# A change to a kernel

A Trainium2 kernel in Tile for eight cores. Each change is traced through the code before it is run; then its result is given, and at the end why.

## The inputs

From the reference program:

~~~python
kernel_name = 'mk_adaln_d1_jaxref_r4_1663d6'
~~~

The reference program's inputs, by name, type and shape, before any split over the cores:

~~~text
L0_attn_hidden_states: bfloat16 [2, 2048, 512]
L0_attn_in_proj_w: bfloat16 [2048, 512]
L0_attn_conv_w: bfloat16 [1024, 1, 4]
L0_attn_conv_b: bfloat16 [1024]
L0_attn_x_proj_w: bfloat16 [160, 1024]
L0_attn_dt_proj_w: bfloat16 [1024, 128]
L0_attn_dt_proj_b: bfloat16 [1024]
L0_attn_A_log: bfloat16 [1024, 16]
L0_attn_D: bfloat16 [1024]
L0_attn_out_proj_w: bfloat16 [512, 1024]
L0_ffn_factors: bfloat16 [8, 512, 512]
L0_ffn_bias: bfloat16 [512]
L0_c: bfloat16 [2, 512]
L0_wmod: bfloat16 [512, 3072]
~~~

## The kernel

This version passes the check below.

~~~python
from contextlib import ExitStack
import numpy as np
import concourse.bass as bass
from concourse import mybir
BF = mybir.dt.bfloat16
F32 = mybir.dt.float32
AF = mybir.ActivationFunctionType
ALU = mybir.AluOpType
GROUPS = [list(range(8))]
W8 = ("core_a", "core_b", "hbm")
P = 128
NST = 16
EPS = 1e-5
NCH = 4
TC = 512
H = 256
NG = NCH * NST
WARM = 5
def input_shard_spec():
    return {
        "L0_attn_hidden_states": ("core_a", None, None),
        "L0_attn_x_proj_w": (None, W8),
        "L0_attn_dt_proj_w": (W8, None),
        "L0_attn_dt_proj_b": (W8,),
        "L0_attn_A_log": (W8, None),
        "L0_attn_D": (W8,),
        "L0_attn_out_proj_w": (None, W8),
        "L0_ffn_factors": (None, W8, None),
        "L0_wmod": (None, W8),
    }
def kernel(tc, ins, outs):
    nc = tc.nc
    x = ins["L0_attn_hidden_states"]
    out = outs[0]
    table_np = np.zeros((8, 4), np.float32)
    for r in range(8):
        table_np[r, r // 4] = 1.0
        table_np[r, 2] = 0.0 if r % 4 == 0 else 1.0
    table_dram = nc.inline_tensor(table_np, name="core_table")
    with ExitStack() as es:
        const = es.enter_context(tc.sbuf_pool(name="const", bufs=1))
        work = es.enter_context(tc.sbuf_pool(name="work", bufs=2))
        small = es.enter_context(tc.sbuf_pool(name="small", bufs=4))
        bcp = es.enter_context(tc.sbuf_pool(name="bcp", bufs=2))
        scp = es.enter_context(tc.sbuf_pool(name="scp", bufs=3))
        psm = es.enter_context(tc.psum_pool(name="psm", bufs=3))
        psb = es.enter_context(tc.psum_pool(name="psb", bufs=2))
        psy = es.enter_context(tc.psum_pool(name="psy", bufs=1))
        es.enter_context(tc.manual_schedule())
        open_colls = []
        ncoll = [0]
        def exchange(dst, src, **word):
            while open_colls:
                yield
            open_colls.append(1)
            ncoll[0] += 1
            with tc.collective(replica_groups=GROUPS, shared_outs=[dst], sems=1, stream=f"x{ncoll[0] % 4}") as cc:
                yield
                (recv,) = cc.sems
                inc = cc.remote_dma_broadcast_einops(dst, src, remote_sem=recv, **word)
                cc.wait_inc(recv, inc, acquire=[dst])
            open_colls.pop()
            yield
        def gather(dst, src, pat="R p f -> S p R f"):
            return exchange(dst, src, repeat=pat)
        def a2a(dst, src, pat="R p S f -> S p R f"):
            return exchange(dst, src, rearrange=pat)
        def run(g):
            for _ in g:
                pass
        zero1 = const.tile([P, 1], F32, name="zero1")
        nc.vector.memset(zero1[:], 0.0)
        warm = const.tile([P, 1], F32, name="warm")
        nc.scalar.activation(warm[:], zero1[:], AF.Silu)
        ones = const.tile([P, P], F32, name="ones")
        nc.gpsimd.memset(ones[:], 1.0)
        ident = const.tile([P, P], BF, name="ident")
        nc.gpsimd.affine_select(out=ident[:], in_=ones[:], pattern=[[1, P]], base=0, channel_multiplier=-1,
                                compare_op=ALU.is_equal, fill=0.0)
        cmod = const.tile([8, P], BF, name="cmod")
        nc.scalar.dma_start(out=cmod[:], in_=ins["L0_c"][:, :].rearrange("b (k p) -> (b k) p", p=P))
        wmod = bcp.tile([P, 4, 384], BF, name="wmod", tag="Ct")
        nc.sync.dma_start(out=wmod[:], in_=ins["L0_wmod"][:, :].rearrange("(k p) n -> p k n", p=P))
        convb = const.tile([8, P], BF, name="convb")
        nc.scalar.dma_start(out=convb[:], in_=ins["L0_attn_conv_b"][:].rearrange("(k p) -> k p", p=P))
        convw = const.tile([P, 8, 4], BF, name="convw")
        nc.scalar.dma_start(out=convw[:], in_=ins["L0_attn_conv_w"][:, :, :].rearrange("(k p) o t -> p k (o t)", p=P))
        winh = [bcp.tile([P, 4, 512], BF, name=f"winh{i}", tag="Bt") for i in range(2)]
        w_in = ins["L0_attn_in_proj_w"]
        def load_wh(i):
            nc.sync.dma_start(out=winh[i // 2][:, 2 * (i % 2):2 * (i % 2) + 2, :],
                              in_=w_in[i * 256:(i + 1) * 256, :].rearrange("(e p) h -> p e h", p=P))
        load_wh(0)
        pid = nc.sync.partition_id()
        q = pid % 4
        win = bcp.tile([P, 512], BF, name="win", tag="Ct")
        xr = [const.tile([P, 512], BF, name=f"xr{c}") for c in range(NCH)]
        def load_x(c):
            nc.sync.dma_start(out=xr[c][:], in_=x[0, bass.ds(q * P + c * TC, P), :])
        xh = const.tile([P, 512], BF, name="xh")
        nc.vector.memset(xh[:], 0.0)
        x4 = x[0].rearrange("(c t) h -> c t h", c=NCH)
        t0 = (q * P + 509) % 512
        nc.sync.dma_start(out=xh[0:3, :], in_=x4[0, bass.ds(t0, 3), :])
        nc.sync.dma_start(out=xh[3:12, :], in_=x4[bass.ds((q + 3) // 4, 3), bass.ds(t0, 3), :])
        load_x(0)
        tab = const.tile([P, 4], F32, name="tab")
        nc.sync.dma_start(out=tab[:], in_=table_dram[bass.ds(pid, 1), :].rearrange("a b -> (a b)").partition_broadcast(P))
        for i in range(1, 4):
            load_wh(i)
        wxp0 = const.tile([P, P], BF, name="wxp0")
        nc.sync.dma_start(out=wxp0[:], in_=ins["L0_attn_x_proj_w"][0:P, :])
        wxp1 = const.tile([32, P], BF, name="wxp1")
        nc.sync.dma_start(out=wxp1[:], in_=ins["L0_attn_x_proj_w"][P:160, :])
        nc.sync.dma_start(out=win[:], in_=w_in[bass.ds(pid * P + 1024, P), :])
        load_x(1)
        dtw = const.tile([P, P], BF, name="dtw")
        nc.sync.dma_start(out=dtw[:], in_=ins["L0_attn_dt_proj_w"][:, :])
        dtb = const.tile([1, P], BF, name="dtb")
        nc.sync.dma_start(out=dtb[:], in_=ins["L0_attn_dt_proj_b"][:].rearrange("(o p) -> o p", o=1))
        alog = const.tile([P, NST], BF, name="alog")
        nc.sync.dma_start(out=alog[:], in_=ins["L0_attn_A_log"][:, :])
        dvec = const.tile([P, 1], BF, name="dvec")
        nc.sync.dma_start(out=dvec[:], in_=ins["L0_attn_D"][:].rearrange("(p o) -> p o", o=1))
        load_x(2)
        load_x(3)
        wout = const.tile([P, 4, P], BF, name="wout")
        nc.sync.dma_start(out=wout[:], in_=ins["L0_attn_out_proj_w"][:, :].rearrange("(k p) e -> p k e", p=P))
        biasr = const.tile([1, 512], BF, name="biasr")
        nc.sync.dma_start(out=biasr[:], in_=ins["L0_ffn_bias"][:].rearrange("(o e) -> o e", o=1))
        epst = const.tile([P, 1], F32, name="epst")
        nc.gpsimd.memset(epst[:], EPS)
        nhalf = const.tile([P, 1], F32, name="nhalf")
        nc.gpsimd.memset(nhalf[:], -0.5)
        onesb = const.tile([16, P], BF, name="onesb")
        S = [const.tile([P, 4, 2, H + 2], BF, name=f"S{g}") for g in range(2)]
        for g in range(2):
            nc.gpsimd.memset(S[g][:, :, :, 0:1], 0.0)
        carry = const.tile([P, NST, 2, 1], BF, name="carry")
        nc.gpsimd.memset(carry[:], 0.0)
        nc.gpsimd.memset(onesb[:], 1.0)
        onesr = const.tile([1, TC], BF, name="onesr")
        nc.gpsimd.memset(onesr[:], 1.0)
        def ln_stats(src, rows, on_pool):
            st = small.tile([P, 6], F32, name="st")
            nc.vector.bn_stats(st[:rows], src)
            mvt = small.tile([P, 2], F32, name="mvt")
            nc.vector.bn_aggr(mvt[:rows], st[:rows])
            rs = small.tile([P, 1], F32, name="rs")
            if on_pool:
                ve = small.tile([P, 1], F32, name="ve")
                nc.gpsimd.tensor_tensor(out=ve[:rows], in0=mvt[:rows, 1:2], in1=epst[:rows], op=ALU.add)
                nc.gpsimd.tensor_tensor(out=rs[:rows], in0=ve[:rows], in1=nhalf[:rows], op=ALU.pow)
            else:
                lv = small.tile([P, 1], F32, name="ve")
                nc.scalar.activation(lv[:rows], mvt[:rows, 1:2], AF.Ln, bias=epst[:rows])
                nc.scalar.activation(rs[:rows], lv[:rows], AF.Exp, scale=-0.5)
            return mvt, rs
        def normalize(src, rows, dst, st):
            nc.vector.tensor_scalar(out=dst, in0=src, scalar1=st[0][:rows, 0:1], scalar2=st[1][:rows],
                                    op0=ALU.subtract, op1=ALU.mult)
        WT = [work.tile([P, 8, 512], BF, name=f"WT{a}", tag=f"WT{a}", bufs=1) for a in range(2)]
        wt_my = work.tile([P, 512], BF, name="wt_my", tag="xn0", bufs=1)
        mods = const.tile([P, 6], F32, name="mods")
        modall = const.tile([P, 8, 6], F32, name="modall")
        gmod = gather(modall[:], mods[:])
        next(gmod)
        def transpose_w(src, pool_, tag):
            tp = pool_.tile([P, 512], BF, name="tpw", tag=tag)
            for k in range(4):
                nc.tensor.transpose(tp[:, k * P:(k + 1) * P], src[:, k * P:(k + 1) * P], ident[:])
            return tp
        def make_wt(e):
            tp = transpose_w(winh[e // 4][:, e % 4, :], psy, "yp")
            if e % 2:
                nc.scalar.activation(WT[0][:, e, :], tp[:], AF.Copy)
            else:
                nc.vector.tensor_copy(WT[0][:, e, :], tp[:])
        ctp = psm.tile([P, 8], BF, name="ctp", tag="mm")
        nc.tensor.transpose(ctp[:], cmod[:], ident[0:8, 0:8])
        csil = const.tile([P, 8], BF, name="csil")
        nc.scalar.activation(csil[:], ctp[:], AF.Silu)
        cbp = psm.tile([P, 8], BF, name="cbp", tag="mm")
        nc.tensor.transpose(cbp[:], convb[:], ident[0:8, 0:8])
        cbt = const.tile([P, 8], F32, name="cbt")
        nc.vector.tensor_copy(cbt[:], cbp[:])
        modp = psm.tile([P, 3, 2], F32, name="modp", tag="mm")
        for j in range(3):
            for k in range(4):
                nc.tensor.matmul(modp[:, j, :], lhsT=wmod[:, k, j * P:(j + 1) * P],
                                 rhs=csil[:, k::4], start=(k == 0), stop=(k == 3))
        nc.vector.tensor_copy(mods[:], modp[:].rearrange("p j b -> p (j b)"))
        run(gmod)
        make_wt(0)
        make_wt(1)
        xn0 = work.tile([P, 512], BF, name="xn0", bufs=1, tag="xn1")
        mv0 = const.tile([P, 2, 2], F32, name="mv0")
        for i, src in enumerate((xh, xr[0])):
            st = small.tile([P, 6], F32, name="st")
            nc.vector.bn_stats(st[:], src[:])
            if i == 1:
                make_wt(2)
            nc.vector.bn_aggr(mv0[:, i, :], st[:])
        ve0 = const.tile([P, 2], F32, name="ve0")
        nc.gpsimd.tensor_tensor(out=ve0[:], in0=mv0[:, :, 1], in1=epst[:].to_broadcast([P, 2]), op=ALU.add)
        rs0 = const.tile([P, 2], F32, name="rs0")
        nc.gpsimd.tensor_tensor(out=rs0[:], in0=ve0[:], in1=nhalf[:].to_broadcast([P, 2]), op=ALU.pow)
        make_wt(3)
        convwf = const.tile([P, 32], F32, name="convwf")
        nc.vector.tensor_copy(convwf[:], convw[:].rearrange("p k t -> p (k t)"))
        cdiag = work.tile([P, 32, P], BF, name="cdiag", tag="OR", bufs=1)
        def conv_diag(i):
            if i % 4 < 2:
                nc.vector.tensor_scalar(out=cdiag[:, i, :], in0=ident[:], scalar1=convwf[:, i:i + 1], scalar2=None, op0=ALU.mult)
            elif i % 4 == 2:
                nc.scalar.activation(cdiag[:, i, :], ident[:], AF.Copy, scale=convwf[:, i:i + 1])
            else:
                nc.gpsimd.tensor_tensor(out=cdiag[:, i, :], in0=ident[:], in1=convwf[:, i:i + 1].to_broadcast([P, P]), op=ALU.mult)
        for i in range(4):
            conv_diag(i)
        make_wt(4)
        normalize(xr[0][:], P, xn0[:], (mv0[:, 1, :], rs0[:, 1:2]))
        normalize(xh[:], P, xh[:], (mv0[:, 0, :], rs0[:, 0:1]))
        tx = psm.tile([P, 4, P], BF, name="tx", tag="mm")
        for k in range(4):
            nc.tensor.transpose(tx[:, k, :], xn0[:, k * P:(k + 1) * P], ident[:])
        th = psm.tile([P, 4, 12], BF, name="th", tag="po", bufs=1)
        for k in range(4):
            nc.tensor.transpose(th[:, k, :], xh[0:12, k * P:(k + 1) * P], ident[0:12, 0:12])
        XPT = const.tile([P, 8, 160], BF, name="XPT")
        xp_my = const.tile([P, 160], BF, name="xp_my")
        mv3 = modall[:].rearrange("p r (j b) -> p (r j) b", b=2)
        mtmp = const.tile([P, 24], F32, name="mtmp")
        nc.vector.tensor_scalar(out=mtmp[:], in0=mv3[:, :, 0], scalar1=tab[:, 0:1], scalar2=None, op0=ALU.mult)
        m = const.tile([P, 24], F32, name="m")
        nc.vector.scalar_tensor_tensor(out=m[:], in0=mv3[:, :, 1], scalar=tab[:, 1:2], in1=mtmp[:], op0=ALU.mult, op1=ALU.add)
        ca1 = const.tile([P, 4], F32, name="ca1")
        nc.vector.tensor_scalar(out=ca1[:], in0=m[:, 4:8], scalar1=1.0, scalar2=None, op0=ALU.add)
        sa, sb = m[:, 0:4], m[:, 12:16]
        w = P + 3
        hTs = {(0,): const.tile([P, 4, 1, w], BF, name="hT0"),
               (1,): const.tile([P, 4, 1, w], BF, name="hT1"),
               (2,): const.tile([P, 4, 1, w], BF, name="hT2"),
               (3,): const.tile([P, 4, 1, w], BF, name="hT3")}
        thv = th[:].rearrange("p k (c f) -> p k c f", f=3)
        def modulate(eng_scalar, dst, src, k):
            if eng_scalar:
                nc.scalar.activation(dst, src, AF.Identity, scale=ca1[:, k:k + 1], bias=sa[:, k:k + 1])
            else:
                nc.vector.tensor_scalar(out=dst, in0=src, scalar1=ca1[:, k:k + 1], scalar2=sa[:, k:k + 1], op0=ALU.mult, op1=ALU.add)
        h0 = hTs[(0,)]
        for k in range(4):
            modulate(k % 2, h0[:, k, 0, 3:w], tx[:, k, :], k)
            modulate(not k % 2, h0[:, k, :, 0:3], thv[:, k, 0:1, :], k)
        nc.vector.tensor_scalar(out=h0[:, :, 0, 0:3], in0=h0[:, :, 0, 0:3], scalar1=tab[:, 2:3], scalar2=None, op0=ALU.mult)
        pwarm = psy.tile([P, TC], F32, name="pwarm", tag="yp")
        for _ in range(WARM):
            nc.tensor.matmul(pwarm[:], lhsT=ident[:], rhs=xr[0][:], start=True, stop=True)
        UA, GA, DL, BC = [None] * NCH, [None] * NCH, [None] * NCH, [None] * NCH
        def deint(ap):
            return ap.rearrange("p t (j two) -> p t two j", two=2)
        def par_out(ap):
            return ap.rearrange("p t (two j) -> p t two j", two=2)
        def inproj(chs, e, ):
            nt = len(chs)
            pp = psm.tile([P, nt, w], F32, name="ph", tag="mm")
            for k in range(4):
                nc.tensor.matmul(pp[:], lhsT=WT[0][:, e, k * P:(k + 1) * P], rhs=hTs[chs][:, k, :, :], start=(k == 0), stop=(k == 3))
            return pp
        def evac_h(chs, e, pp, dve):
            hp = work.tile([P, len(chs), w], BF, name=f"hp{len(chs)}", bufs=3)
            if dve:
                nc.vector.tensor_copy(hp[:], pp[:])
            else:
                nc.scalar.activation(hp[:], pp[:], AF.Copy)
            return hp
        def conv(chs, e, hp, pool_, tag):
            pc = pool_.tile([P, len(chs), P], F32, name="pc", tag=tag)
            for t in range(4):
                nc.tensor.matmul(pc[:], lhsT=cdiag[:, e * 4 + t, :], rhs=hp[:, :, t:t + P], start=(t == 0), stop=(t == 3))
            return pc
        def evac_u(u, e, pc, silu):
            nc.scalar.activation(par_out(u[:, e]), deint(pc[:]), AF.Silu if silu else AF.Identity, bias=cbt[:, e:e + 1])
        def send_tile(nt, name):
            return work.tile([P, 8, nt, P], BF, name=name, tag=f"ugs{nt}", bufs=3 - nt)
        def recv_tile(nt, name):
            return const.tile([P, 8, nt, P], BF, name=name)
        step = [-1]
        def short(shape, dt_, name):
            po_free = 0 <= step[0] < 38
            return psm.tile(shape, dt_, name=name, tag="po" if po_free else "mm", bufs=1 if po_free else 3)
        def fl(t):
            return t[:].rearrange("p r t f -> p r (t f)")
        def xproj(chs, u):
            nt = len(chs)
            dl = work.tile([P, nt * P], BF, name="dl", bufs=1)
            bc = work.tile([32, nt * P], BF, name="bc", bufs=1)
            pd = psm.tile([P, nt, P], F32, name="pd", tag="mm")
            for e in range(8):
                nc.tensor.matmul(pd[:], lhsT=XPT[:, e, 0:P], rhs=u[:, e], start=(e == 0), stop=(e == 7))
            pb = psm.tile([32, nt, P], F32, name="pb", tag="mm")
            for e in range(8):
                nc.tensor.matmul(pb[:], lhsT=XPT[:, e, P:160], rhs=u[:, e], start=(e == 0), stop=(e == 7))
            yield
            nc.scalar.activation(dl[:], pd[:].rearrange("p t f -> p (t f)"), AF.Copy)
            nc.scalar.activation(bc[:], pb[:].rearrange("p t f -> p (t f)"), AF.Copy)
            yield dl, bc
        def send_dl_bc(chs, dl, bc):
            nt = len(chs)
            DLt = recv_tile(nt, f"DL{chs[0]}")
            yield from gather(fl(DLt), dl[:])
            BCd = nc.dram_tensor(f"BC{chs[0]}", [32, nt * 2, 8, 64], BF)
            yield from gather(BCd[:, :, :, :], bc[:].rearrange("p (t j) -> p t j", j=64), "R p t j -> S p t R j")
            for t, c in enumerate(chs):
                DL[c] = DLt[:, :, t, :]
                BC[c] = BCd[:, 2 * t:2 * t + 2, :, :].rearrange("n t r j -> n t (r j)")
        def send_u(chs, u):
            Ut = recv_tile(len(chs), f"U{chs[0]}")
            yield from a2a(fl(Ut), fl(u))
            for t, c in enumerate(chs):
                UA[c] = Ut[:, :, t, :]
        def send_g(chs, gt):
            Gt = recv_tile(len(chs), f"G{chs[0]}")
            yield from a2a(fl(Gt), fl(gt))
            for t, c in enumerate(chs):
                GA[c] = Gt[:, :, t, :]
        def front_now(chs, u, raw, side):
            pps, pcs = {}, {}
            for e in range(2):
                pps[e] = inproj(chs, e)
            for e in range(9):
                if e < 8:
                    hp = evac_h(chs, e, pps.pop(e), raw or e % 2 == 0)
                    if e < 6:
                        pps[e + 2] = inproj(chs, e + 2)
                    side(e)
                    pcs[e] = conv(chs, e, hp, psb, "pb2")
                if e > 0:
                    pc = pcs.pop(e - 1)
                    evac_u(u, e - 1, pc, True)
        c0, c1 = (0,), (1,)
        sts, xns = {}, {}
        gG = gather(WT[1][:], wt_my[:])
        gX = gather(XPT[:], xp_my[:])
        def ln_late(c, e):
            if e == 0:
                sts[c] = ln_stats(xr[c][:], P, True)
            else:
                xns[c] = work.tile([P, 512], BF, name=f"xn{c}", tag=f"xn{c % 2}", bufs=1)
                normalize(xr[c][:], P, xns[c][:], sts[c])
        def side0(e):
            if e < 7:
                for i in range(4 * e + 4, 4 * e + 8):
                    conv_diag(i)
            if e < 3:
                make_wt(5 + e)
            if e == 3:
                side0.tpx = psy.tile([P, 160], BF, name="tpx", tag="yp")
                nc.tensor.transpose(side0.tpx[:, 0:P], wxp0[:], ident[:])
                nc.tensor.transpose(side0.tpx[:, P:160], wxp1[:], ident[0:32, 0:32])
            if e == 5:
                nc.vector.tensor_copy(xp_my[:], side0.tpx[:])
                run(gX)
                next(gG)
                side0.tp = transpose_w(win, psy, "yp")
            if e == 7:
                nc.vector.tensor_copy(wt_my[:], side0.tp[:])
                run(gG)
        u0 = send_tile(1, "u0")
        next(gX)
        front_now(c0, u0, False, side0)
        ln_late(1, 0)
        ln_late(1, 1)
        xg = xproj(c0, u0)
        next(xg)
        dl, bc = next(xg)
        run(send_dl_bc(c0, dl, bc))
        run(send_u(c0, u0))
        tx1 = psm.tile([P, 4, P], BF, name="tx", tag="mm")
        for k in range(4):
            nc.tensor.transpose(tx1[:, k, :], xns[1][:, k * P:(k + 1) * P], ident[:])
        modulate(0, hTs[c1][:, 0, :, 0:3], thv[:, 0, 1:2, :], 0)
        for k in range(4):
            if k:
                modulate(0, hTs[c1][:, k, :, 0:3], thv[:, k, 1:2, :], k)
            modulate(1, hTs[c1][:, k, 0, 3:w], tx1[:, k, :], k)
        nc.vector.tensor_scalar(out=m[:, 16:20], in0=m[:, 16:20], scalar1=1.0, scalar2=None, op0=ALU.add)
        cb1 = m[:, 16:20]
        gvs = {}
        for nm, i0 in (("ga", 8), ("gb", 20)):
            g_ = m[:, i0:i0 + 4]
            sg = const.tile([P, 4], F32, name=nm + "s")
            nc.vector.tensor_scalar(out=sg[:], in0=g_, scalar1=0.0, scalar2=2.0, op0=ALU.is_ge, op1=ALU.mult)
            ab = const.tile([P, 4], F32, name=nm + "a")
            nc.vector.scalar_tensor_tensor(out=ab[:], in0=g_, scalar=-1.0, in1=g_, op0=ALU.mult, op1=ALU.max)
            nc.vector.tensor_scalar(out=ab[:], in0=ab[:], scalar1=0.25, scalar2=None, op0=ALU.max)
            gv = const.tile([P, 4], F32, name=nm + "v")
            nc.vector.scalar_tensor_tensor(out=gv[:], in0=sg[:], scalar=-1.0, in1=ab[:], op0=ALU.add, op1=ALU.mult)
            gvs[nm] = gv
        aneg = const.tile([P, NST], F32, name="aneg")
        tp = psm.tile([P, P], BF, name="tpd", tag="mm")
        nc.tensor.transpose(tp[:], dtw[:], ident[:])
        dtwt = const.tile([P, P], BF, name="dtwt")
        nc.vector.tensor_copy(dtwt[:], tp[:])
        dvf = const.tile([P, 1], F32, name="dvf")
        nc.vector.tensor_copy(dvf[:], dvec[:])
        ddiag = const.tile([P, P], BF, name="ddiag")
        nc.vector.tensor_scalar(out=ddiag[:], in0=ident[:], scalar1=dvf[:], scalar2=None, op0=ALU.mult)
        def pview(ap):
            return ap.rearrange("p r (t j) -> p t r j", t=2)
        chunk = [dict() for _ in range(NCH)]
        def prep(c):
            d = chunk[c]
            while DL[c] is None:
                yield
            DLv = pview(DL[c])
            dt = work.tile([P, 2, TC], F32, name="dt")
            e1 = work.tile([P, 2, TC], F32, name="e1", bufs=1)
            def v_():
                pd = short([P, TC], F32, "pdt")
                nc.tensor.matmul(pd[:], lhsT=dtb[:], rhs=onesr[:], start=True, stop=False)
                nc.tensor.matmul(pd[:], lhsT=dtwt[:], rhs=DLv[:, v_.par], start=False, stop=True)
                return pd
            for v_.par in range(2):
                nc.scalar.activation(e1[:, v_.par, :], v_()[:], AF.Abs)
                yield
            if c > 0:
                nc.scalar.activation(e1[:], e1[:], AF.Exp, scale=-1.0)
                yield
                nc.scalar.activation(e1[:], e1[:], AF.Ln, bias=1.0)
                yield
                yield
            else:
                for par in range(2):
                    nc.scalar.activation(e1[:, par, :], e1[:, par, :], AF.Exp, scale=-1.0)
                    nc.scalar.activation(e1[:, par, :], e1[:, par, :], AF.Ln, bias=1.0)
            for v_.par in range(2):
                nc.vector.scalar_tensor_tensor(out=dt[:, v_.par, :], in0=v_()[:], scalar=0.0, in1=e1[:, v_.par, :], op0=ALU.max, op1=ALU.add)
                if c > 0:
                    yield
            dts = work.tile([P, TC], F32, name="dts")
            nc.vector.tensor_tensor(out=dts[:], in0=dt[:, 0, :], in1=dt[:, 1, :], op=ALU.add)
            while UA[c] is None:
                yield
            U = pview(UA[c])
            dtu = work.tile([P, 2, TC], BF, name="dtu")
            nc.vector.tensor_tensor(out=dtu[:].rearrange("p t (r j) -> p t r j", j=64), in0=dt[:].rearrange("p t (r j) -> p t r j", j=64), in1=U, op=ALU.mult)
            d.update(dt=dt, dts=dts, dtu=dtu, U=U)
            yield
        def side1(e):
            if e in (0, 1):
                ln_late(e + 2, 0)
            if e in (2, 3):
                ln_late(e, 1)
            if e >= 5:
                next(pg0)
        u1 = send_tile(1, "u1")
        pg0 = prep(0)
        front_now(c1, u1, True, side1)
        nc.scalar.preload_act_table_set("natural_log_exp_and_others")
        nc.scalar.activation(aneg[:], alog[:], AF.Exp)
        nc.vector.tensor_scalar(out=aneg[:], in0=aneg[:], scalar1=-1.0, scalar2=None, op0=ALU.mult)
        run(pg0)
        xg1 = xproj(c1, u1)
        next(xg1)
        for k in range(4):
            for c in (2, 3):
                modulate(0, hTs[(c,)][:, k, :, 0:3], thv[:, k, c:c + 1, :], k)
        def prep_q0(c):
            d = chunk[c]
            bs = small.tile([16, TC], BF, name="bs", bufs=1)
            nc.sync.dma_start(out=bs[:], in_=BC[c][0:16, 0, :])
            cs = small.tile([16, TC], BF, name="cs", bufs=1)
            nc.sync.dma_start(out=cs[:], in_=BC[c][16:32, 0, :])
            yield
            yield
            bcm = small.tile([16, TC], BF, name="bcm", bufs=1)
            nc.gpsimd.tensor_tensor(out=bcm[:], in0=bs[:], in1=cs[:], op=ALU.mult)
            pq = short([P, TC], F32, "pq")
            yield
            nc.tensor.matmul(pq[:], lhsT=onesb[:], rhs=bcm[:], start=True, stop=True)
            q0 = work.tile([P, TC], BF, name="q0")
            nc.scalar.activation(q0[:], pq[:], AF.Copy)
            yield
            nc.gpsimd.tensor_tensor(out=q0[:], in0=q0[:], in1=d["dtu"][:, 0, :], op=ALU.mult)
            d["q0"] = q0
            yield
        def silu_run(*tiles):
            for t_ in tiles:
                f = t_[:].rearrange("p e t f -> p (e t f)")
                nc.scalar.activation(f, f, AF.Silu)
            nc.scalar.preload_act_table_set("natural_log_exp_and_others")
        raw = [()]
        def front(chs):
            nt = len(chs)
            hT = hTs[chs]
            prev = None
            for k in range(5):
                cur = None
                if k < 4:
                    cur = psm.tile([P, nt, P], BF, name="tph", tag="mm")
                    for t, c in enumerate(chs):
                        nc.tensor.transpose(cur[:, t, :], xns[c][:, k * P:(k + 1) * P], ident[:])
                if k > 0:
                    modulate(1, hT[:, k - 1, :, 3:w], prev[:], k - 1)
                prev = cur
                yield
            u = send_tile(nt, f"u{chs[0]}")
            pps, hps, pcs = {}, {}, {}
            for e in range(10):
                if 1 <= e <= 8:
                    hps[e - 1] = evac_h(chs, e - 1, pps.pop(e - 1), False)
                if e >= 3:
                    evac_u(u, e - 3, pcs.pop(e - 3), False)
                if e < 8:
                    pps[e] = inproj(chs, e)
                if e >= 2:
                    pcs[e - 2] = conv(chs, e - 2, hps.pop(e - 2), psm, "mm")
                yield
            evac_u(u, 7, pcs.pop(7), False)
            yield
            silu_run(*raw[0], u)
            raw[0] = ()
            yield
            xg = xproj(chs, u)
            next(xg)
            yield
            yield
            dl, bc = next(xg)
            yield
            yield from send_dl_bc(chs, dl, bc)
            yield from send_u(chs, u)
        def send1():
            dl, bc = next(xg1)
            yield
            yield from send_dl_bc(c1, dl, bc)
            yield from send_u(c1, u1)
        def gates(chs):
            gt = send_tile(2, f"g{chs[0]}")
            prev = None
            for e in range(9):
                if e > 0:
                    nc.scalar.activation(par_out(gt[:, e - 1]), deint(prev[:]), AF.Copy)
                if e == 8:
                    break
                pp = prev = psm.tile([P, 2, P], F32, name="pg", tag="mm")
                for t, c in enumerate(chs):
                    for k in range(4):
                        nc.tensor.matmul(pp[:, t, :], lhsT=WT[1][:, e, k * P:(k + 1) * P], rhs=hTs[(c,)][:, k, 0, 3:w], start=(k == 0), stop=(k == 3))
                yield
            raw[0] = (gt,)
            while raw[0]:
                yield
            yield from send_g(chs, gt)
        wts = {}
        def out_prep():
            tp = short([P, 512], BF, "tpo")
            for k in range(4):
                nc.tensor.transpose(tp[:, k * P:(k + 1) * P], wout[:, k, :], ident[:])
            wo_my = work.tile([P, 512], BF, name="wo_my", tag="xn0", bufs=1)
            nc.scalar.activation(wo_my[:], tp[:], AF.Copy)
            WOF = const.tile([P, 12, 512], BF, name="WOF")
            WO, WF = WOF[:, 0:8], WOF[:, 8:12]
            yield from gather(WO, wo_my[:])
            wts.update(WO=WO, WF=WF)
            def gate_row(nm):
                gv = gvs[nm]
                dg = work.tile([P, 4, P], F32, name="dg", bufs=1)
                for k in range(4):
                    nc.gpsimd.tensor_tensor(out=dg[:, k, :], in0=ident[:], in1=gv[:, k:k + 1].to_broadcast([P, P]), op=ALU.mult)
                    if k % 2:
                        yield
                rp = short([P, 512], F32, "rp")
                for k in range(4):
                    nc.tensor.matmul(rp[:, k * P:(k + 1) * P], lhsT=ones[:], rhs=dg[:, k, :], start=True, stop=True)
                row = work.tile([P, 512], BF, name=nm + "row", bufs=1)
                nc.scalar.activation(row[:], rp[:], AF.Copy)
                yield row
            for row in gate_row("ga"):
                yield
            for e in range(8):
                nc.gpsimd.tensor_tensor(out=WO[:, e, :], in0=WO[:, e, :], in1=row[:], op=ALU.mult)
                yield
            fac = work.tile([64, 8, 512], BF, name="fac", tag="OR", bufs=1)
            nc.sync.dma_start(out=fac[:], in_=ins["L0_ffn_factors"][:, :, :].rearrange("r p e -> p r e"))
            for row in gate_row("gb"):
                yield
            pf = short([64, 512], F32, "pf")
            for r in range(8):
                nc.tensor.matmul(pf[:], lhsT=ident[0:64, 0:64], rhs=fac[:, r, :], start=(r == 0), stop=(r == 7))
            wf_my = work.tile([64, 512], BF, name="wf_my", tag="xn0", bufs=1)
            nc.scalar.activation(wf_my[:], pf[:], AF.Copy, scale=float(8 ** -0.5))
            WFd = nc.dram_tensor("WFd", [8, 64, 512], BF)
            yield from gather(WFd[:, :, :], wf_my[:], "R p f -> S R p f")
            yield
            nc.sync.dma_start(out=WF, in_=WFd[:, :, :].rearrange("(k t) p e -> (t p) k e", t=2))
            yield
            br = const.tile([1, 512], BF, name="br")
            nc.vector.tensor_tensor(out=br[:], in0=biasr[:], in1=row[0:1, :], op=ALU.mult)
            for k in range(4):
                nc.gpsimd.tensor_tensor(out=WF[:, k, :], in0=WF[:, k, :], in1=row[:], op=ALU.mult)
                yield
            wts.update(br=br)
        def send_y(c):
            YR = work.tile([P, 8, P], BF, name="YR")
            chunk[c]["YR"] = YR
            yield from a2a(YR[:], chunk[c]["ys"][:])
        def out_phase(c):
            YR = chunk[c]["YR"]
            last = c == NCH - 1
            po = psm.tile([P, 512], F32, name="po", tag="mm" if c == 1 else "po", bufs=3 if c == 1 else 1)
            nc.tensor.matmul(po[:], lhsT=ident[:], rhs=xr[c][:], start=True, stop=False)
            for e in range(8):
                nc.tensor.matmul(po[:], lhsT=YR[:, e, :], rhs=wts["WO"][:, e, :], start=False, stop=(e == 7))
            yield
            yield
            mvt, rs = ln_stats(po[:], P, True)
            nm = small.tile([P, 1], F32, name="nm")
            nc.gpsimd.tensor_tensor(out=nm[:], in0=mvt[:, 0:1], in1=rs[:], op=ALU.mult)
            nc.gpsimd.tensor_tensor(out=nm[:], in0=zero1[:], in1=nm[:], op=ALU.subtract)
            yield
            yield
            xn2 = work.tile([P, 512], BF, name="xn2", bufs=1)
            nc.scalar.activation(xn2[:], po[:], AF.Identity, scale=rs[:], bias=nm[:])
            yield
            yield
            h2 = work.tile([P, 4, P], BF, name="h2", bufs=1)
            tp = psm.tile([P, 4, P], BF, name="tp2", tag="mm")
            for k in range(4):
                nc.tensor.transpose(tp[:, k, :], xn2[:, k * P:(k + 1) * P], ident[:])
            for k in range(4):
                if last and k % 2:
                    nc.vector.tensor_scalar(out=h2[:, k, :], in0=tp[:, k, :], scalar1=cb1[:, k:k + 1], scalar2=sb[:, k:k + 1], op0=ALU.mult, op1=ALU.add)
                else:
                    nc.scalar.activation(h2[:, k, :], tp[:, k, :], AF.Identity, scale=cb1[:, k:k + 1], bias=sb[:, k:k + 1])
            yield
            nc.tensor.matmul(po[:], lhsT=onesb[0:1, :], rhs=wts["br"][:], start=False, stop=False, skip_group_check=True)
            for k in range(4):
                nc.tensor.matmul(po[:], lhsT=h2[:, k, :], rhs=wts["WF"][:, k, :], start=False, stop=(k == 3), skip_group_check=True)
            yield
            ot = work.tile([P, 512], BF, name="ot", bufs=1)
            if last:
                nc.vector.tensor_copy(ot[:, 0:H], po[:, 0:H])
                nc.scalar.activation(ot[:, H:TC], po[:, H:TC], AF.Copy)
            else:
                nc.scalar.activation(ot[:], po[:], AF.Copy)
            OR = work.tile([P, 8, 512], BF, name="OR", tag=("OR", "WT0", "WT1", "OR")[c], bufs=1)
            yield from gather(OR[:], ot[:])
            yield
            for b in range(2):
                nc.sync.dma_start(out=out[b, c * TC:(c + 1) * TC, :].rearrange("(q p) h -> p q h", p=P), in_=OR[:, 4 * b:4 * b + 4, :])
            yield
        Bts, Cts, As, Bs, Zs, yps = {}, {}, {}, {}, {}, {}
        def load_b(k):
            if 2 * k < NG:
                c, n = divmod(2 * k, NST)
                Bts[k] = bcp.tile([P, 2, 2, TC], BF, name="Bt", tag="Bt")
                nc.sync.dma_start(out=Bts[k][:], in_=BC[c][n:n + 2].partition_broadcast(P))
        def load_c(k):
            if 2 * k < NG:
                c, n = divmod(2 * k, NST)
                Cts[k] = bcp.tile([P, 2, 2, TC], BF, name="Ct", tag="Ct")
                nc.sync.dma_start(out=Cts[k][:], in_=BC[c][16 + n:18 + n].partition_broadcast(P))
        def exps(g):
            if g >= NG:
                return
            c, n = divmod(g, NST)
            d = chunk[c]
            assert "dt" in d, (g, [t[1].__name__ for t in tasks])
            a01 = scp.tile([P, 2, TC], BF, name="a01", bufs=5)
            nc.scalar.activation(a01[:], d["dt"][:], AF.Exp, scale=aneg[:, n:n + 1])
            a2 = scp.tile([P, TC], F32, name="a2", bufs=4)
            nc.scalar.activation(a2[:], d["dts"][:], AF.Exp, scale=aneg[:, n:n + 1])
            As[g] = (a01, a2)
        def input_b(g):
            if g >= NG:
                return
            c, n = divmod(g, NST)
            b = scp.tile([P, 2, TC], BF, name="b")
            nc.vector.tensor_tensor(out=b[:], in0=chunk[c]["dtu"][:], in1=Bts[g // 2][:, g % 2], op=ALU.mult)
            Bs[g] = b
        def input_p(g):
            if g >= NG:
                return
            b = Bs[g]
            pr = scp.tile([P, TC], BF, name="pr", bufs=2)
            nc.vector.tensor_tensor(out=pr[:], in0=As[g][0][:, 1, :], in1=b[:, 0, :], op=ALU.mult)
            pb2 = psb.tile([P, TC], F32, name="pb2")
            nc.tensor.matmul(pb2[:], lhsT=ident[:], rhs=b[:, 1, :], start=True, stop=False)
            nc.tensor.matmul(pb2[:], lhsT=ident[:], rhs=pr[:], start=False, stop=True)
            Bs[g] = pb2
        def scan(g):
            c, n = divmod(g, NST)
            s = S[n // 4 % 2]
            a2 = As[g][1]
            pb2 = Bs.pop(g)
            for bb in range(2):
                sl = slice(bb * H, (bb + 1) * H)
                nc.vector.tensor_tensor_scan(out=s[:, n % 4, bb, 1:H + 1], data0=a2[:, sl], data1=pb2[:, sl],
                                             initial=s[:, n % 4, bb, 0:1], op0=ALU.mult, op1=ALU.add)
        def outputs(g):
            c, n = divmod(g, NST)
            s = S[n // 4 % 2]
            a01 = As.pop(g)[0]
            z = scp.tile([P, 2, TC], BF, name="z", bufs=4)
            Ct = Cts[g // 2]
            tail = g >= NG - 2
            ez = nc.vector if tail else nc.gpsimd
            ez.tensor_tensor(out=z[:, 1, :].rearrange("p (b h) -> p b h", b=2), in0=s[:, n % 4, :, 1:H + 1],
                                    in1=Ct[:, g % 2, 1, :].rearrange("p (b h) -> p b h", b=2), op=ALU.mult)
            w_ = scp.tile([P, 2, H], BF, name="w")
            nc.vector.tensor_tensor(out=w_[:], in0=a01[:, 0, :].rearrange("p (b h) -> p b h", b=2), in1=s[:, n % 4, :, 0:H], op=ALU.mult)
            ez = nc.vector if g == NG - 1 else nc.gpsimd
            ez.tensor_tensor(out=z[:, 0, :], in0=w_[:].rearrange("p b h -> p (b h)"), in1=Ct[:, g % 2, 0, :], op=ALU.mult)
            if n % 4 == 3 and c < NCH - 1:
                nc.gpsimd.tensor_copy(carry[:, n - 3:n + 1], s[:, :, :, H:H + 1])
            if g % 4 == 1 and 4 <= g + 3 < NG:
                k = (g + 3) // 4 % 4
                nc.gpsimd.tensor_copy(S[k % 2][:, :, :, 0:1], carry[:, 4 * k:4 * k + 4])
            Zs[g] = z
        def accumulate(g):
            if g < 0 or g >= NG:
                return
            c, n = divmod(g, NST)
            d = chunk[c]
            if n == 0:
                yps[c] = psy.tile([P, 2, TC], F32, name="yp")
                for par in range(2):
                    nc.tensor.matmul(yps[c][:, par, :], lhsT=ddiag[:], rhs=d["U"][:, par], start=True, stop=False)
                nc.tensor.matmul(yps[c][:, 0, :], lhsT=ident[:], rhs=d["q0"][:], start=False, stop=False)
            z = Zs.pop(g)
            for par in (1, 0):
                nc.tensor.matmul(yps[c][:, par, :], lhsT=ident[:], rhs=z[:, par, :], start=False, stop=(n == NST - 1))
        def finish_y(c):
            ys = work.tile([P, 8, P], BF, name="ys", bufs=1)
            ysv = ys[:].rearrange("p r (j t) -> p t r j", t=2)
            ypv = yps[c][:].rearrange("p t (r j) -> p t r j", j=64)
            if c < NCH - 1:
                nc.vector.tensor_tensor(out=ysv, in0=ypv, in1=pview(GA[c]), op=ALU.mult)
            else:
                for par in (1, 0):
                    nc.vector.tensor_tensor(out=ysv[:, par], in0=ypv[:, par], in1=pview(GA[c])[:, par], op=ALU.mult)
            chunk[c]["ys"] = ys
        LAG = 3
        tasks = []
        TASKS = [
            (0, 2, lambda: prep_q0(0)),
            (0, 2, send1),
            (0, lambda g: 2 if g < 1 or g > 15 else 1, lambda: front((2,))),
            (5, lambda g: 2 if g > 13 else 1, lambda: gates((0, 1))),
            (5, 1, lambda: prep(1)),
            (13, 1, lambda: prep_q0(1)),
            (19, 1, lambda: send_y(0)),
            (21, 1, lambda: prep(2)),
            (19, 1, out_prep),
            (18, lambda g: 2 if g < 19 or g > 33 else 1, lambda: front((3,))),
            (24, lambda g: 2 if g > 32 else 1, lambda: gates((2, 3))),
            (29, 1, lambda: prep_q0(2)),
            (35, 1, lambda: send_y(1)),
            (36, 1, lambda: prep(3)),
            (39, 1, lambda: out_phase(0)),
            (45, 1, lambda: prep_q0(3)),
            (47, 1, lambda: out_phase(1)),
            (51, 1, lambda: send_y(2)),
            (54, lambda g: 1 if g < 61 else 3, lambda: out_phase(2)),
        ]
        load_b(0)
        load_c(0)
        load_b(1)
        load_c(1)
        exps(0)
        exps(1)
        input_b(0)
        input_p(0)
        input_b(1)
        load_b(2)
        exps(2)
        for g in range(NG):
            for start, rate, make in TASKS:
                if start == g:
                    tasks.append((rate, make()))
            step[0] = g
            input_b(g + 2)
            if g % 2 == 1:
                load_b((g + 1) // 2 + 2)
            accumulate(g - LAG)
            for t in list(tasks):
                for _ in range(t[0](g) if callable(t[0]) else t[0]):
                    if next(t[1], "end") == "end":
                        tasks.remove(t)
                        break
            exps(g + 3)
            scan(g)
            if g == 0:
                input_p(1)
            input_p(g + 2)
            outputs(g)
            if g % 2 == 1:
                load_c(g // 2 + 2)
            if g % NST == LAG - 1 and g > NST:
                finish_y(g // NST - 1)
        for t in tasks:
            run(t[1])
        for g in range(NG - LAG, NG):
            accumulate(g)
        finish_y(NCH - 1)
        run(send_y(NCH - 1))
        run(out_phase(NCH - 1))
~~~

## The check

Each version is built for the chip and then run in the instruction-level simulator with its race detector on. The run must end, and the outputs must be finite and agree with the reference within bounds. A version can fail by a data race, a semaphore race, a deadlock, NaN or inf, wrong values, a read of memory that it has not written, or a refusal by the build. The simulator fills memory that was never written with NaN and refuses most reads of bytes that still belong to an earlier tile. Tile gives a tile its slot at its first write; tiles of one tag take their slots in the order in which the code first writes them, while other ready work may be reordered; a deadlock over slots is found when the kernel is built.

## Change 1, to the kernel above

~~~diff
--- before.py
+++ after.py
@@ -60,7 +60,6 @@
                 inc = cc.remote_dma_broadcast_einops(dst, src, remote_sem=recv, **word)
                 cc.wait_inc(recv, inc, acquire=[dst])
             open_colls.pop()
-            yield
         def gather(dst, src, pat="R p f -> S p R f"):
             return exchange(dst, src, repeat=pat)
         def a2a(dst, src, pat="R p S f -> S p R f"):
@@ -309,10 +308,11 @@
             nt = len(chs)
             DLt = recv_tile(nt, f"DL{chs[0]}")
             yield from gather(fl(DLt), dl[:])
+            for t, c in enumerate(chs):
+                DL[c] = DLt[:, :, t, :]
             BCd = nc.dram_tensor(f"BC{chs[0]}", [32, nt * 2, 8, 64], BF)
             yield from gather(BCd[:, :, :, :], bc[:].rearrange("p (t j) -> p t j", j=64), "R p t j -> S p t R j")
             for t, c in enumerate(chs):
-                DL[c] = DLt[:, :, t, :]
                 BC[c] = BCd[:, 2 * t:2 * t + 2, :, :].rearrange("n t r j -> n t (r j)")
         def send_u(chs, u):
             Ut = recv_tile(len(chs), f"U{chs[0]}")
@@ -421,23 +421,40 @@
                 nc.tensor.matmul(pd[:], lhsT=dtb[:], rhs=onesr[:], start=True, stop=False)
                 nc.tensor.matmul(pd[:], lhsT=dtwt[:], rhs=DLv[:, v_.par], start=False, stop=True)
                 return pd
-            for v_.par in range(2):
-                nc.scalar.activation(e1[:, v_.par, :], v_()[:], AF.Abs)
-                yield
-            if c > 0:
+            def plus(par, v):
+                nc.vector.scalar_tensor_tensor(out=dt[:, par, :], in0=v[:], scalar=0.0, in1=e1[:, par, :], op0=ALU.max, op1=ALU.add)
+            if c == 0:
+                for v_.par in range(2):
+                    nc.scalar.activation(e1[:, v_.par, :], v_()[:], AF.Abs)
+                    yield
+                for v_.par in range(2):
+                    e1p = e1[:, v_.par, :]
+                    nc.scalar.activation(e1p, e1p, AF.Exp, scale=-1.0)
+                    nc.scalar.activation(e1p, e1p, AF.Ln, bias=1.0)
+                    plus(v_.par, v_())
+            else:
+                v_.par = 0
+                v = v_()
+                yield
+                nc.scalar.activation(e1[:, 0, :], v[:], AF.Abs)
+                v_.par = 1
+                v = v_()
+                yield
+                nc.scalar.activation(e1[:, 1, :], v[:], AF.Abs)
+                yield
                 nc.scalar.activation(e1[:], e1[:], AF.Exp, scale=-1.0)
                 yield
                 nc.scalar.activation(e1[:], e1[:], AF.Ln, bias=1.0)
                 yield
-                yield
-            else:
-                for par in range(2):
-                    nc.scalar.activation(e1[:, par, :], e1[:, par, :], AF.Exp, scale=-1.0)
-                    nc.scalar.activation(e1[:, par, :], e1[:, par, :], AF.Ln, bias=1.0)
-            for v_.par in range(2):
-                nc.vector.scalar_tensor_tensor(out=dt[:, v_.par, :], in0=v_()[:], scalar=0.0, in1=e1[:, v_.par, :], op0=ALU.max, op1=ALU.add)
-                if c > 0:
-                    yield
+                v_.par = 0
+                v = v_()
+                yield
+                plus(0, v)
+                v_.par = 1
+                v = v_()
+                yield
+                plus(1, v)
+                yield
             dts = work.tile([P, TC], F32, name="dts")
             nc.vector.tensor_tensor(out=dts[:], in0=dt[:, 0, :], in1=dt[:, 1, :], op=ALU.add)
             while UA[c] is None:
@@ -476,8 +493,9 @@
             yield
             bcm = small.tile([16, TC], BF, name="bcm", bufs=1)
             nc.gpsimd.tensor_tensor(out=bcm[:], in0=bs[:], in1=cs[:], op=ALU.mult)
+            yield
+            yield
             pq = short([P, TC], F32, "pq")
-            yield
             nc.tensor.matmul(pq[:], lhsT=onesb[:], rhs=bcm[:], start=True, stop=True)
             q0 = work.tile([P, TC], BF, name="q0")
             nc.scalar.activation(q0[:], pq[:], AF.Copy)
@@ -519,12 +537,12 @@
                 yield
             evac_u(u, 7, pcs.pop(7), False)
             yield
-            silu_run(*raw[0], u)
+            silu_run(u, *raw[0])
             raw[0] = ()
+            yield
             yield
             xg = xproj(chs, u)
             next(xg)
-            yield
             yield
             dl, bc = next(xg)
             yield
@@ -559,46 +577,44 @@
                 nc.tensor.transpose(tp[:, k * P:(k + 1) * P], wout[:, k, :], ident[:])
             wo_my = work.tile([P, 512], BF, name="wo_my", tag="xn0", bufs=1)
             nc.scalar.activation(wo_my[:], tp[:], AF.Copy)
+            yield
+            fac = work.tile([64, 8, 512], BF, name="fac", tag="OR", bufs=1)
+            nc.sync.dma_start(out=fac[:], in_=ins["L0_ffn_factors"][:, :, :].rearrange("r p e -> p r e"))
             WOF = const.tile([P, 12, 512], BF, name="WOF")
             WO, WF = WOF[:, 0:8], WOF[:, 8:12]
             yield from gather(WO, wo_my[:])
             wts.update(WO=WO, WF=WF)
-            def gate_row(nm):
-                gv = gvs[nm]
-                dg = work.tile([P, 4, P], F32, name="dg", bufs=1)
+            dgs, rows = {}, {}
+            for nm in ("ga", "gb"):
+                dgs[nm] = work.tile([P, 4, P], F32, name="dg", bufs=2)
                 for k in range(4):
-                    nc.gpsimd.tensor_tensor(out=dg[:, k, :], in0=ident[:], in1=gv[:, k:k + 1].to_broadcast([P, P]), op=ALU.mult)
+                    nc.gpsimd.tensor_tensor(out=dgs[nm][:, k, :], in0=ident[:], in1=gvs[nm][:, k:k + 1].to_broadcast([P, P]), op=ALU.mult)
                     if k % 2:
                         yield
-                rp = short([P, 512], F32, "rp")
-                for k in range(4):
-                    nc.tensor.matmul(rp[:, k * P:(k + 1) * P], lhsT=ones[:], rhs=dg[:, k, :], start=True, stop=True)
-                row = work.tile([P, 512], BF, name=nm + "row", bufs=1)
-                nc.scalar.activation(row[:], rp[:], AF.Copy)
-                yield row
-            for row in gate_row("ga"):
-                yield
-            for e in range(8):
-                nc.gpsimd.tensor_tensor(out=WO[:, e, :], in0=WO[:, e, :], in1=row[:], op=ALU.mult)
-                yield
-            fac = work.tile([64, 8, 512], BF, name="fac", tag="OR", bufs=1)
-            nc.sync.dma_start(out=fac[:], in_=ins["L0_ffn_factors"][:, :, :].rearrange("r p e -> p r e"))
-            for row in gate_row("gb"):
-                yield
             pf = short([64, 512], F32, "pf")
             for r in range(8):
                 nc.tensor.matmul(pf[:], lhsT=ident[0:64, 0:64], rhs=fac[:, r, :], start=(r == 0), stop=(r == 7))
             wf_my = work.tile([64, 512], BF, name="wf_my", tag="xn0", bufs=1)
             nc.scalar.activation(wf_my[:], pf[:], AF.Copy, scale=float(8 ** -0.5))
+            yield
+            for nm in ("ga", "gb"):
+                rp = short([P, 512], F32, "rp")
+                for k in range(4):
+                    nc.tensor.matmul(rp[:, k * P:(k + 1) * P], lhsT=ones[:], rhs=dgs[nm][:, k, :], start=True, stop=True)
+                rows[nm] = work.tile([P, 512], BF, name=nm + "row", bufs=1)
+                nc.scalar.activation(rows[nm][:], rp[:], AF.Copy)
+                yield
             WFd = nc.dram_tensor("WFd", [8, 64, 512], BF)
             yield from gather(WFd[:, :, :], wf_my[:], "R p f -> S R p f")
-            yield
-            nc.sync.dma_start(out=WF, in_=WFd[:, :, :].rearrange("(k t) p e -> (t p) k e", t=2))
-            yield
+            for e in range(8):
+                nc.gpsimd.tensor_tensor(out=WO[:, e, :], in0=WO[:, e, :], in1=rows["ga"][:], op=ALU.mult)
+                if e == 3:
+                    nc.sync.dma_start(out=WF, in_=WFd[:, :, :].rearrange("(k t) p e -> (t p) k e", t=2))
+                yield
             br = const.tile([1, 512], BF, name="br")
-            nc.vector.tensor_tensor(out=br[:], in0=biasr[:], in1=row[0:1, :], op=ALU.mult)
+            nc.gpsimd.tensor_tensor(out=br[:], in0=biasr[:], in1=rows["gb"][0:1, :], op=ALU.mult)
             for k in range(4):
-                nc.gpsimd.tensor_tensor(out=WF[:, k, :], in0=WF[:, k, :], in1=row[:], op=ALU.mult)
+                nc.gpsimd.tensor_tensor(out=WF[:, k, :], in0=WF[:, k, :], in1=rows["gb"][:], op=ALU.mult)
                 yield
             wts.update(br=br)
         def send_y(c):
@@ -745,16 +761,16 @@
         tasks = []
         TASKS = [
             (0, 2, lambda: prep_q0(0)),
+            (5, 1, lambda: prep(1)),
+            (21, 1, lambda: prep(2)),
             (0, 2, send1),
-            (0, lambda g: 2 if g < 1 or g > 15 else 1, lambda: front((2,))),
-            (5, lambda g: 2 if g > 13 else 1, lambda: gates((0, 1))),
-            (5, 1, lambda: prep(1)),
+            (0, lambda g: 2 if g < 1 else 1, lambda: front((2,))),
+            (5, 1, lambda: gates((0, 1))),
             (13, 1, lambda: prep_q0(1)),
             (19, 1, lambda: send_y(0)),
-            (21, 1, lambda: prep(2)),
-            (19, 1, out_prep),
-            (18, lambda g: 2 if g < 19 or g > 33 else 1, lambda: front((3,))),
-            (24, lambda g: 2 if g > 32 else 1, lambda: gates((2, 3))),
+            (18, 1, out_prep),
+            (17, lambda g: 2 if g < 21 else 1, lambda: front((3,))),
+            (19, 1, lambda: gates((2, 3))),
             (29, 1, lambda: prep_q0(2)),
             (35, 1, lambda: send_y(1)),
             (36, 1, lambda: prep(3)),
~~~

### Trace

**Step 1. The diff, hunk by hunk.**
- `exchange`: the trailing `yield` after `open_colls.pop()` goes, so a chain of exchanges closes one collective and opens the next within one `next`.
- `send_dl_bc`: `DL[c]` is set before the BC gather.
- `prep`: for c > 0 each `v` (`pdt`, tag "po", one slot while step < 38) is written in one trip and read in the next. The c == 0 path interleaves `plus`.
- `prep_q0`: one more trip before `pq`.
- `front`: argument order in `silu_run`; one yield moves from after `next(xg)` to before `xproj`.
- `out_prep`: `fac` (tag "OR", bufs=1) is loaded before the WO gather; `dg` gets two buffers; `pf` comes before the two `rp`; WO scaling follows the WFd gather; `br` moves to gpsimd.
- `TASKS`: order, starts and rates change: `front((3,))` at 17, `out_prep` at 18, `gates((2, 3))` at 19.

**Step 2. `exchange` and `send1`.** Could two collectives be open at once? `while open_colls: yield` still guards entry, and `pop` follows the `with`. At g=0 `send1` copies `dl`, `bc` and opens DL. At g=1 it closes DL, sets `DL[1]`, opens and closes BC, and opens U. At g=2 it sets `UA[1]`. `prep(1)` starts at 5, so all its inputs exist.

**Step 3. `prep` deadlines.** `prep(1)`: trips 1 to 9 fall on g=5..13. Trip 9 runs `d.update`. `exps(16)` is called at g=13 after the tasks, so the assert holds with nothing to spare. `prep(2)` at 21 ends at 29, where `exps(32)` is called, provided `DL[2]` is set by 21. `prep(3)` at 36 reaches trip 9 at 44, before `exps(48)` at 45.

**Step 4. When is `DL[2]` set?** `front((2,))` makes two trips at g=0, then one each, so trip n falls at g=n-2. Trips 1-5 are the transposes, 6-15 the e loop, 16 the last `evac_u`, 17 silu, 18 empty, 19 xproj, 20 the copies. Trip 21 (g=19) opens the DL gather, trip 22 (g=20) sets `DL[2]`, trip 23 (g=21) sets `BC[2]`, and trip 24 (g=22) sets `UA[2]`. The deadline holds. `gates((0, 1))` sets `raw` at 13, is released by the silu at 15 and sends by 16.

**Step 5. `prep_q0`.** Six trips at rate 1: 13..18 for c=1, against `accumulate(16)` at 19; 29..34 against 35; 45..50 against 51. For c=0 at rate 2, `q0` exists at g=2, and `accumulate(0)` is at 3. All hold.

**Step 6. `front((3,))` and `gates((2, 3))`.** `front((3,))` makes two trips at g=17..20, then trip n at g=n+12. Its trip 5, the last modulate, is the first trip of g=19 and stands earlier in the list than `gates`, so `hTs[(3,)]` is written before it is read. The last conv (e=9 computes `conv(chs, 7, ...)`) is trip 15, at g=27. This date matters for `cdiag`.

**Step 7. `fac` and the "OR" slot.** `cdiag` is `tag="OR", bufs=1`, and `fac` has the same tag. Does the new place of `fac` come after the last use of `cdiag`? `out_prep` starts at 18: trip 1 does `tpo` and `wo_my`; trip 2, at g=19, emits `nc.sync.dma_start(out=fac[:], ...)`. By step 6 `lhsT=cdiag[:, e * 4 + t, :]` is still read by convolutions up to g=27. So the `fac` DMA must wait for matmuls emitted eight steps later. In the old code the load came after the WO gather, a gate row and eight scaling trips, later than those convolutions.

**Step 8. What stands behind that DMA?** `load_b` and `load_c` issue on `nc.sync` too. At g=19 `load_b(12)` precedes the tasks, but `load_c(11)` at g=19 and `load_b(13)` at g=21 follow `fac`. `Bts[13]` feeds `input_b(26)` at g=24, whose product feeds the `pb2` matmuls of `input_p(26)` on TensorE at g=24. `Cts[11]` feeds `outputs(22)`, then the matmuls of `accumulate(22)` at g=25. These matmuls precede the g=27 convolutions on TensorE, and the Trainium skill's tensor engine page says that matmuls start and complete in program order. In the written order the cycle is: `fac` waits for conv at g=27, conv is behind `input_p(26)`, that needs `load_b(13)`, and that is behind `fac` on the sync queue.

**Step 9. Could reordering open it?** The check says that other ready work may be reordered, so a scheduler free to lift `load_b(13)` over `fac` would avoid the cycle. The kernel enters `tc.manual_schedule()`, which points to the written order being kept; its definition is not printed. The rest of the loop fits program order exactly: `load_b` comes just after the last reader of its slot, `a2` has four buffers for four live steps, and `z` has four. This question stays partly open.

**Step 10. "po" with one slot.** `out_prep` finds the collective held by `front((2,))` at 19, 20 and 21, opens at 22 and closes at 23. The `dg` trips take 23..26 and `pf` falls at 27. `prep(2)` writes a `v` at g=26 and reads it with `plus(0, v)` at g=27. `out_prep` stands before `prep(2)` in the list, so `pf` is written to "po" while `v` has a reader still to be emitted. The same happens at 28 with `rp` against the second `v`. The readers here are DVE instructions that do not depend on the tile that waits for them, so separate engine queues alone would not cycle. A builder that allots slots strictly in written order would stop here as well.

**Step 11. The remaining places.** WFd: `gates((2, 3))` holds the collective at 29 and 30; `out_prep` opens at 31 and closes at 32. WO scaling runs 32..39, and its e=7 precedes `out_phase(0)` in the list at 39. `br` is registered at 44, and trip 8 of `out_phase(0)` is at 46. `front((3,))` opens DL at 33, so `DL[3]` is set at 34 and `UA[3]` at 36. `send_y(1)` follows at 36, after `finish_y(1)` at 34. `br` on gpsimd has only SBUF operands, which is legal. `dg` grows by 2 KiB per partition; a rough sum near 193 KiB stays under 208.

**Step 12. Weighing.** Values, deadlines and operand rules hold. The fault is the early `fac` load into the slot of the live `cdiag`, ahead of the B and C loads on the same queue, with the "po" overlap second. In written order the slot wait is circular and should be found at build. A scheduler that moves later sync loads over `fac` would let it through. The forecast is a deadlock.

Verdict before the run: it deadlocks (chance of passing: 22 in 100).

### Result

The version deadlocked.

~~~text
concourse.bass_interp.DeadlockException: Deadlock detected!
Tile fac_1536 (needed by I-1537, InstDMACopy from kernel.py::582) is waiting for a slot of tag 'OR' of pool 'work' (bufs=1); all of that tag's slots are held by cdiag_260.
Tile a2_1870 (needed by I-1871, InstActivation from kernel.py::689) is waiting for a slot of tag 'a2' (without tag= or offset=, a tile's tag is its name) of pool 'scp' (bufs=4); all of that tag's slots are held by a2_1663, a2_1717, a2_1770, a2_1821.
If the tiles on a line above must be live at the same time, raise bufs= for their tag or give some of them another tag.
Core 0, ins I-1568, InstDMACopy from kernel.py::679 deadlocked waiting for instruction I-1537, InstDMACopy from kernel.py::582 to start in instruction I-1568
Core 0, ins I-1625, InstDMACopy from kernel.py::674 deadlocked waiting for instruction I-1568, InstDMACopy from kernel.py::679 to start in instruction I-1625
Core 0, ins I-1679, InstDMACopy from kernel.py::679 deadlocked waiting for instruction I-1625, InstDMACopy from kernel.py::674 to start in instruction I-1679
Core 0, ins I-1679, InstDMACopy from kernel.py::679 deadlocked waiting for instruction I-1568, InstDMACopy from kernel.py::679 to start in instruction I-1679
Core 0, ins I-1727, InstTensorTensor from kernel.py::725 deadlocked waiting for instruction I-1568, InstDMACopy from kernel.py::679 to complete in instruction I-1727
Core 0, ins I-1730, InstTensorTensor from kernel.py::730 deadlocked waiting for instruction I-1568, InstDMACopy from kernel.py::679 to complete in instruction I-1730
Core 0, ins I-1730, InstTensorTensor from kernel.py::730 deadlocked waiting for instruction I-1727, InstTensorTensor from kernel.py::725 to start in instruction I-1730
Core 0, ins I-1734, InstDMACopy from kernel.py::674 deadlocked waiting for instruction I-1625, InstDMACopy from kernel.py::674 to start in instruction I-1734
[cut]
~~~

## Trying a fix

Steps 7 and 8 found it: fac_1536 waits for cdiag_260's only 'OR' slot, I-1537 (line 582) blocks sync load I-1568 (line 679), and its readers I-1727 and I-1730 starve. The load can follow front((3,))'s last convolution at g=27, where out_prep's pf trip stands after it.

~~~diff
--- before.py
+++ after.py
@@ -579,6 +579,4 @@
             nc.scalar.activation(wo_my[:], tp[:], AF.Copy)
             yield
-            fac = work.tile([64, 8, 512], BF, name="fac", tag="OR", bufs=1)
-            nc.sync.dma_start(out=fac[:], in_=ins["L0_ffn_factors"][:, :, :].rearrange("r p e -> p r e"))
             WOF = const.tile([P, 12, 512], BF, name="WOF")
             WO, WF = WOF[:, 0:8], WOF[:, 8:12]
@@ -592,4 +590,6 @@
                     if k % 2:
                         yield
+            fac = work.tile([64, 8, 512], BF, name="fac", tag="OR", bufs=1)
+            nc.sync.dma_start(out=fac[:], in_=ins["L0_ffn_factors"][:, :, :].rearrange("r p e -> p r e"))
             pf = short([64, 512], F32, "pf")
             for r in range(8):
~~~

Tasks run in order of start, so front((3,)), started at 17, makes trip 15 before out_prep's pf trip at g=27. The fac load then waits only for earlier matmuls, with no spare trip. No space is added. The one-slot "po" overlap remains: pf waits for plus(0, v) on the vector engine, which needs nothing from pf. The likely outcome is a pass; a hidden slot cycle or race is the risk. Chance of passing: 77 in 100.

The patched version passed the check.

The pass confirms that moving the `fac` load behind the last convolution cures the fault; the patched version was not run on a chip. What it gives up is the early load: `fac` is now requested in the same trip as the `pf` matmuls that read it. The order also rests on `front((3,))` finishing its convolutions at g=27 with no trip to spare. The rest of the change stays.

## Why change 1 failed

The message supplies the deciding rule: in a kernel whose manual schedule covers the DMA's queue, as `tc.manual_schedule()` does here, a DMA that waits for its tile's slot holds back the loads emitted after it on the same queue. Those loads fed work ahead of the slot's last readers, so the wait was circular. Before the change `fac` came at g=34 and the last convolution at g=31, which protected the shared slot.

On a chip. The build stops while the instructions are being ordered, so no program exists and nothing reaches a chip.

The trace in hindsight. The forecast of a deadlock was right, and steps 7 and 8 decided it; g=19, g=27, `load_c(11)`, `load_b(13)` and `input_p(26)` all recount.

Step 9 says the loop "fits program order exactly" and lists `z`. `accumulate(g - LAG)` runs before `outputs(g)`, so three z tiles are live against four buffers. Its open question, whether later sync loads may pass `fac`, is settled by the message's wait for the `fac` DMA to start.

Step 10's second suspicion, `pf` written to "po" at g=27 ahead of `plus(0, v)`, recounts. The patched version keeps that order and passes, so step 12 should not have listed it as part of the fault.

Step 11's "near 193 KiB" rests on no printed sum; the pass shows only that the patched version fits.

To carry over. When a change moves the first write of a tile earlier in a manually scheduled Tile kernel, find every other tile of its tag and date the last reader against the new write. If that reader comes later, check whether anything queued behind the waiting write on its queue feeds work that must precede the reader.
